# Transformer block (attention, MLP) followed by graph attention, two sequences

A Trainium2 kernel in Tile, and a series of changes to it. Each change is traced through the code, then its result is given.

The kernel normalises two sequences of 2048 tokens, projects queries, keys and values, runs 16-head softmax attention and an MLP, and ends with graph attention. Operands are split into a high and a low part so that several matmuls on TensorE recover the precision; queries, keys, key differences and values pass through DRAM tensors such as `qk_dram` and `ud_dram`. `attend` walks 32 units per head, and after the loads of each unit a `Background` generator advances by the amount that `PACES` gives, which projects later groups through the single PSUM bank `misc`. `Slots` maps each tag to a ring of one-buffer slots in SBUF or PSUM. `Order` records the engine calls, queues them per engine by estimated ready time, and issues them with `keep_in_program_order`, except SP calls whose `after` is not 0; Tile adds the semaphores and the waits for slots.

## The inputs

The reference program's inputs, by name, type and shape:

~~~text
x: float32 [2, 2048, 512]
cond_1024: float32 [2, 512]
mask_BxSxSx11_ik0: int32 [2, 2048, 2048, 11]
L0_cond_Wq: float32 [512, 512]
L0_cond_bq: float32 [512]
L0_cond_Wk: float32 [512, 512]
L0_cond_bk: float32 [512]
L0_cond_Wv: float32 [512, 512]
L0_cond_bv: float32 [512]
L0_cond_Wo: float32 [512, 512]
L0_cond_bo: float32 [512]
L0_cond_Wln1: float32 [512, 1024]
L0_cond_bln1: float32 [1024]
L0_cond_Wln2: float32 [512, 1024]
L0_cond_bln2: float32 [1024]
L0_cond_W1: float32 [512, 2048]
L0_cond_b1: float32 [2048]
L0_cond_W2: float32 [2048, 512]
L0_cond_b2: float32 [512]
L1_cond_W_self: float32 [512, 1024]
L1_cond_b_self: float32 [512]
L1_cond_w_bias: float32 [11]
L1_cond_b_bias: float32 []
L1_cond_Wq: float32 [2, 512, 512]
L1_cond_bq: float32 [2, 512]
L1_cond_Wk: float32 [2, 512, 512]
L1_cond_bk: float32 [2, 512]
L1_cond_Wout: float32 [2, 16, 32, 512]
L1_cond_bout: float32 [2, 512]
~~~

## The kernel

This version passes the check below. Parts that the changes do not touch are left out, as marked.

~~~python
import math
from collections import deque
from contextlib import ExitStack, contextmanager
import concourse.bass as bass
import concourse.tile as tile
from concourse import mybir
from concourse.bass import ds, ts
from concourse.masks import make_identity
from concourse._compat import with_exitstack
F32 = mybir.dt.float32
F32R = mybir.dt.float32r
F16 = mybir.dt.float16
BF16 = mybir.dt.bfloat16
I32 = mybir.dt.int32
AF = mybir.ActivationFunctionType
ALU = mybir.AluOpType
AX = mybir.AxisListType
PSUM = bass.MemoryType.PSUM
DRAM = bass.MemoryType.DRAM
P = 128
B, S, D = 2, 2048, 512
KC = D // P
H, HD = 16, 32
NG = H // 4
FF = 2048
NFC = FF // P
NT = S // P
TB = 512
NTB = S // TB
NU = NTB * NT // 2
VC = 1 + 2 * HD
M = 20
L = 11
HM = H * M
NR = 4 * M
GR = 36
SCALE = 1.0 / math.sqrt(HD)
TOP = 14 * math.log(2.0) / SCALE
EPS = 1e-5
SHARES = 512, 528, 820
LOW, WEIGH = 9, 11
EQ = 4
PACES = {0: 0.9, 1: 1.25, 2: 0.93, 14: 0.93, 21: 1.35, 22: 0.53, 28: 0.55}
NEG = 9000000000000000.0
# ... lines 45 to 73 left out
def meet(a, b):
    return all(a[i] < b[i + 1] and b[i] < a[i + 1] for i in range(0, len(a), 2))
def covers(a, b):
    return all(a[i] <= b[i] and b[i + 1] <= a[i + 1] for i in range(0, len(a), 2))
class Use:
    def __init__(self, tile, last):
        self.tile, self.writes, self.reads, self.all = tile, [], [], set()
        self.before = last.all if last is not None else ()
class Order:
    LATENCY = {"PE": dict(PE=0, ACT=230, DVE=290, POOL=270, SP=100),
# ... lines 84 to 87 left out
    def __init__(self, tc):
        self.tc, self.on, self.gate = tc, False, None
        self.ops, self.uses, self.home = [], {}, {}
        self.data = 0.0
        self.bundle = None
        self.free = dict.fromkeys(self.LATENCY, 0.0)
        self.kind = dict.fromkeys(self.LATENCY)
        self.port, self.owner = 0.0, None
    def add(self, engine, call, name, args, kw):
        op = self.bundle
        if op is None or op.calls and op.engine != engine:
# ... lines 99 to 115 left out
        def wait(other, read=False):
            if other is op:
                return
            if other.engine == engine and not other.after:
                late = self.LATENCY[engine][engine] if read else 0
            else:
                late = self.LATENCY[other.engine][engine] + other.after
                if op.kind in (HALF, SHORT):
                    late -= 106
            deps[other] = max(deps.get(other, 0), other.cost + late)
        for a, write in [(a, False) for a in ins] + [(a, True) for a in outs]:
# ... lines 127 to 131 left out
            for other in met:
                wait(other, not write)
            if write:
                for box, other in use.reads:
# ... lines 136 to 150 left out
    def together(self, engine):
        op = self.bundle = Op()
        op.engine, op.calls, op.cost, op.deps, op.start = engine, [], 0, {}, None
        op.port, op.behind, op.last = False, None, None
        op.index = len(self.ops)
        self.ops.append(op)
        yield
        self.bundle = None
    def flush(self):
# ... lines 160 to 162 left out
        def ready(op):
            t = max((d.start + late + (d.wait if late else 0) for d, late in op.deps.items()),
                    default=0.0)
            heapq.heappush(pend[op.engine], (t, op.index, op))
        def port(op):
            if not op.port:
                return 0.0
            late = op.engine == "POOL" and self.owner is not None and self.owner.engine == "DVE"
            return self.port + late * self.LATENCY["DVE"]["POOL"]
# ... lines 172 to 227 left out
        for op in done:
            first = None
            for call, args, kw in op.calls:
                ins = call(*args, **kw)
                first = first or ins
                if op.after == 0 or op.engine != "SP":
                    self.tc.keep_in_program_order(ins)
            op.last = ins
            if op.behind is not None and op.engine == "POOL":
                self.tc.add_manual_dep(first.ins, op.behind.last.ins.name, mybir.DependencyInfo(
# ... lines 238 to 240 left out
AHEAD = 100.0
LAUNCH, DONE = 1000.0, 1800.0
BANK = 2048
HALF, SHORT = "half", "short"
SWITCH = {"PE": 90.0, "ACT": 1283.0}
def kind(engine, name, args, ins):
    if engine == "PE":
        wide = ins[0].dtype not in (F16, BF16)
        return F32 if wide else SHORT if math.prod(c for _, c in args[0].ap[1:]) < 128 else HALF
    if engine == "ACT" and name == "activation":
        f = args[2]
        return None if f in (AF.Identity, AF.Relu, AF.Square) else f
    return None
def shares_port(engine, name, out, ins, kw):
    if engine not in ("DVE", "POOL") or name == "dma_start":
        return False
    size = lambda a: math.prod(c for _, c in a.ap[1:])
    ours = [a for a in ins if size(a) > 1 or size(out) == 1]
    if engine == "POOL":
        return bool(ours)
    ours = [a for a in ours if getattr(a.tensor, "space", None) != PSUM]
    if name in ("tensor_copy", "tensor_scalar") and len(ours) == 1:
        return getattr(out.tensor, "space", None) != PSUM and kw.get("accum_out") is None
    return len(ours) > 1
def cost(engine, name, out, ins, kw):
# ... lines 266 to 276 left out
    if engine == "PE":
        wide = ins[0].dtype == F32
        passes = 1 if not wide else 2 if name == "transpose" else 4
        return max(25.0, n * 0.4167 * passes + 2.7), 0.0
    if engine == "ACT":
        return (52 if psum else 93) + 0.8325 * n + 93 * min(pointers, 1), 0.0
    if engine == "POOL":
        return (36 + 0.83 * n, 0.0) if not ins else (161 + 0.833 * n, 0.0) \
            if name == "tensor_scalar" else (146 + (1.89 if out.dtype != F32R else 2.1) * n, 0.0)
    fast = name in ("tensor_copy", "tensor_scalar", "memset") and not psum
    return 66 + (0.525 if fast else 1.05) * n_in + 60 * min(pointers, 2), 0.0
class Engine:
    def __init__(self, order, name, engine):
        self.order, self.name, self.engine = order, name, engine
    def __getattr__(self, name):
        call = getattr(self.engine, name)
        if not self.order.on:
            return call
        return lambda *args, **kw: self.order.add(self.name, call, name, args, kw)
class Slots:
    def __init__(self, order, pool, plan):
        self.order, self.pool, self.plan, self.turn = order, pool, plan, {}
    def __call__(self, tag, shape, dtype, name):
        ring = self.plan.get(tag, [tag])
        i = self.turn[tag] = self.turn.get(tag, -1) + 1
        slot = ring[i % len(ring)]
        t = self.pool.tile(shape, dtype, name=name, tag=slot)
        self.order.home[t.tensor.name] = slot
        return t
def places():
# ... lines 307 to 310 left out
    plan = {
        "raw": q, "wv": [f"v{i}" for i in range(4)], "wg_a": w((5, 7)),
        "wg_b": ["w1"], "x_a": w((7, 9), (2, 4)), "vs_a": ["w4", "eh2", "w0"],
        "hf_a": ["el0", "el1"], "kf_a": ["h8", "el3"], "hh0": h((0, 4)), "hl0": h((4, 8)),
        "hh1": ["eh0"], "hl1": ["eh1"], "ones": ["el2"],
        "squares": ["l0"], "g_c": ["l1"], "g_b": ["l2"], "w2": ["vf0", "ab0", "el0", "el1"],
        "bnd": ["h9"], "mag": ["el3"], "part": ["eh2"], "mod_row": ["w9"],
        "va": w((2, 4), (0, 2)), "va_rest": ["l2", "l3"], "el": el,
        "ab": ["ab0", "ab1"], "sums": ["l0"], "os": ["l4", "l5"],
        "vs": w((4, 5)), "bv": ["vf1"], "bo": w((6, 7)), "qk2": w((15, 17)), "u2": ["h9"],
        "wg": w((5, 7)), "x": w((7, 9)), "kf": ["h8"], "uf": ["l1"], "vf": ["vf0"], "qf": ["vf0"],
        "hf": ["vf0"],
        "m2": ["m2_0", "m2_1"], "m1": ["m1_0", "m1_1"], "tr": ["tr_0", "tr_1"],
        "m3": ["m3_0", "m3_1"], "mv": ["mv_0", "mv_1"], "rstd": ["rstd_0", "rstd_1"],
        "bn": ["bn_0", "bn_1"],
        "wo": [f"v{i}" for i in range(4)], "xr": ["vf0", "vf1"], "ob": ["h8", "h9"],
        "oo2": w((15, 17)), "x1_a": w((7, 9)), "ob_b": ["l9"], "oo2_b": ["v2"],
        "w": w((4, 6), (7, 9), (2, 4), (14, 15), (11, 13), (9, 10), (15, 17), (10, 11), (13, 14),
               (0, 2)),
        "w8": ["eh0", "eh1"], "w16": q, "gh": h((0, 4), (8, 9)), "gl": h((4, 8), (9, 10)),
        "x1": ["v0", "v1"], "hf_m": ["v3"], "wr": ["ab0", "ab1"] + el[2:4], "gf": el[0:2],
        "g2": ["eh2"], "b2": w((6, 7)), "res": el[2:4] + ["ab0", "ab1"],
        "wbl": ["l0"], "ai": ["l1", "vf0", "vf1"], "af": ["l2"], "cv": ["l3"], "lab1": ["l4", "l5", "l6", "l7"],
        "cvt": ["l8"], "oo": ["l9"],
        "fw": ["vf0", "vf1"], "fv": ["ab0", "ab1"], "fs": ["v2"], "fq": ["l0", "l1", "l2", "l3"],
        "ws": ["ab0", "ab1"] + el[2:4], "ft": ["v2"],
        "kbd": ["l4", "l5", "l6", "l7"], "gc": ["l4", "l5", "l6", "l7"], "kv": ["l8"], "kh": ["m1_0", "m1_1"],
        "x2t": ["vf0", "vf1", "ab0", "ab1"], "oos": ["l0", "l1", "l2", "l3"], "sc": ["v0", "v1", "v2"],
        "rwr": ["v3"], "gar": ["h2"], "gmx": ["mv_0", "mv_1"], "gsm": ["tr_0", "tr_1"], "o": el[2:4],
    }
    return plan
# ... lines 342 to 346 left out
):
    nc = tc.nc
    const = ctx.enter_context(tc.tile_pool(name="const", bufs=1))
    dram = ctx.enter_context(tc.tile_pool(name="dram", bufs=1, space=DRAM))
    sb_pool = ctx.enter_context(tc.tile_pool(name="slots", bufs=1))
    ps_pool = ctx.enter_context(tc.tile_pool(name="banks", bufs=1, space=PSUM))
    ident = const.tile([P, P], F32, name="ident", tag="ident")
    make_identity(nc, ident)
    order = Order(tc)
    T, V, A, G, Q = (Engine(order, n, e) for n, e in (
        ("PE", nc.tensor), ("DVE", nc.vector), ("ACT", nc.scalar), ("POOL", nc.gpsimd),
        ("SP", nc.sync)))
    sb = Slots(order, sb_pool, places())
    bank = Slots(order, ps_pool, {
        "up": ["s0", "s1", "s2", "av", "misc"], "late": ["av", "misc"], "st": ["s0", "s1", "s2"], "mx0": ["x0", "x1"],
        "mx1": ["x2"], "ph": ["x1", "x2", "av"], "gs": ["misc", "s0", "s1"], "gp": ["s2", "x0"],
        "pg": ["x1", "x2", "av"]})
    def fixed(shape, name, dtype=F32):
        return const.tile(shape, dtype, name=name, tag=name)
    def load(t, src):
        Q.dma_start(out=t, in_=src)
        return t
    def copy(eng, dst, src):
        if eng is A:
            A.copy(dst, src)
        elif eng is G:
            G.tensor_scalar(dst, src, 1.0, 0.0, ALU.mult, ALU.add)
        else:
            V.tensor_copy(dst, src)
    def split(hi, lo, src, eh, el):
        copy(eh, hi, src)
        el.tensor_tensor(lo, src, hi if hi.dtype == F16 else hi.bitcast(F32), ALU.subtract)
    def mm3(acc, lh, ll, rh, rl, start, stop):
        T.matmul(acc, lhsT=lh, rhs=rh, start=start, stop=False)
        T.matmul(acc, lhsT=lh, rhs=rl, start=False, stop=False)
        T.matmul(acc, lhsT=ll, rhs=rh, start=False, stop=stop)
    kpf = lambda w: w.rearrange("(k p) f -> p k f", p=P)
    eps = fixed([P, 1], "eps")
    G.memset(eps, EPS)
    mods = fixed([P, 2, 2 * KC, B], "mods")
    qb_c = fixed([P, B, KC, 2], "qb_c")
    gsum = fixed([P, B * NT], "gsum")
    x40 = fixed([P, KC, B, M], "x40")
    qk_dram = [[dram.tile([2, D, S], F16, name=f"qk_{b}_{w}", tag=f"qk_{b}_{w}")
                for w in range(2)] for b in range(B)]
    ud_dram = [dram.tile([2, D, S // 2], F16, name=f"ud_{b}", tag=f"ud_{b}") for b in range(B)]
    h_dram = [[dram.tile([2, KC, P, TB], F32, name=f"h_{b}_{tb}", tag=f"h_{b}_{tb}")
               for tb in range(NTB)] for b in range(B)]
    v_dram = [dram.tile([S, H * VC], F16, name=f"v_{b}", tag=f"v_{b}") for b in range(B)]
    o_dram = [[dram.tile([S, P], F32, name=f"o_{b}_{g}", tag=f"o_{b}_{g}")
               for g in range(NG)] for b in range(B)]
    x1_dram = [dram.tile([TB, D], F32, name=f"x1_{i}", tag=f"x1_{i}") for i in range(B * NTB)]
    x2_dram = [dram.tile([TB, D], F32, name=f"x2_{i}", tag=f"x2_{i}") for i in range(B * NTB)]
    lab_dram = [dram.tile([P, 4 * M], F32, name=f"lab_{i}", tag=f"lab_{i}") for i in range(B * NT)]
    w_dram = [[dram.tile([P, 2 * KC * P], F32, name=f"w_{n}_{g}", tag=f"w_{n}_{g}")
               for g in range(NG)] for n in range(2)]
    vmul_dram = dram.tile([1, D], F32, name="vmul_row", tag="vmul_row")
    cond_dram = dram.tile([B, D], F32, name="cond_row", tag="cond_row")
    row_dram = [dram.tile([P, 32], F16, name=f"row_{n}", tag=f"row_{n}") for n in range(4)]
    def load_x(b, tb, tag):
        return [load(sb(tag, [P, 2, D], F32, f"x_{b}_{tb}_{i}"),
                     x[b, tb * TB + i * TB // 2:tb * TB + (i + 1) * TB // 2, :]
                     .rearrange("(t p) f -> p t f", p=P)) for i in range(2)]
    order.on = True
    cond_t = load(fixed([P, KC, B], "cond_t"), condT)
    bln = [load(fixed([P, 2 * KC], f"bln{i}"), bc) for i, bc in enumerate((bln1C, bln2C))]
    bqk = fixed([P, 2, KC], "bqk")
    for i, src in enumerate((bqC, bkC)):
        load(bqk[:, i], src)
    x_first = [load_x(0, 0, "x_a")]
    w_ln = sb("raw", [P, KC, 2, D], F32, "w_ln")
# ... lines 418 to 422 left out
    def load_qk(i, cols):
        for n, src in enumerate((Wq, Wk)):
            load(w_qk[i][:, n], kpf(src)[:, :, cols])
    def raw_qk(g):
        return w_qk[0] if g == 0 else w_qk[1][:, :, :, ts(g - 1, P)]
# ... lines 428 to 433 left out
    def modulation(i, oc, w, pm):
        for k in range(KC):
            T.matmul(pm[:, 0:B], lhsT=w(k), rhs=cond_t[:, k, :], start=(k == 0),
                     stop=(k == KC - 1))
        yield
        V.tensor_scalar(mods[:, i, oc, :], pm[:, 0:B], bln[i][:, oc:oc + 1],
                        1.0 if oc < KC else 0.0, ALU.add, ALU.add)
        yield
    n_up = [0]
    def up():
        n_up[0] += 1
        return bank("up", [P, TB], F32, f"up_{n_up[0]}")
    def late():
        n_up[0] += 1
        return bank("late", [P, TB], F32, f"late_{n_up[0]}")
    def misc():
        n_up[0] += 1
        return bank("misc", [P, TB], F32, f"misc_{n_up[0]}")
# ... lines 452 to 477 left out
    def balance(g0, g1):
# ... lines 479 to 488 left out
        A.activation(bnd, bound[:, 0:2 * KC].rearrange("p (n g) -> p n g", n=2)[:, :, gs], AF.Sqrt,
                     scale=1024.0)
        V.tensor_tensor(bnd, bnd, mag, ALU.add)
        V.tensor_scalar(bnd, bnd, 2.0 ** -40, None, ALU.max)
        V.reciprocal(mag[:, 0], bnd[:, 0])
        V.tensor_tensor(mag[:, 0], mag[:, 0], bnd[:, 1], ALU.mult)
        A.activation(mag[:, 1], mag[:, 0], AF.Sqrt)
        V.tensor_scalar(qk_scale[:, 0, gs].bitcast(I32), mag[:, 1].bitcast(I32), 0x7F800000, None,
                        ALU.bitwise_and)
        V.tensor_scalar(bnd[:, 0].bitcast(I32), mag[:, 1].bitcast(I32), 0x7F800000, 0x7F800000,
                        ALU.bitwise_xor, ALU.bitwise_and)
        V.tensor_scalar(qk_scale[:, 1, gs], bnd[:, 0], 0.5, None, ALU.mult)
        V.tensor_tensor(bqk[:, :, gs], bqk[:, :, gs], qk_scale[:, :, gs], ALU.mult)
    def split_weights(n, g, tag):
        t = sb(tag, [P, 2, KC, P], F32R, f"w{n}_{g}")
        for i in range(2):
            k2 = slice(2 * i, 2 * i + 2)
            split(t[:, 0, k2], t[:, 1, k2], raw_qk(g)[:, n, k2], A, V if g == 0 and n else G)
        return t
    def store_weights(n, g, t):
        Q.dma_start(out=w_dram[n][g], in_=t.bitcast(F32).rearrange("p v k c -> p (v k c)"))
    w_first = [split_weights(n, 0, "wg_a") for n in range(2)]
    w_v, vmul = [], []
    def value_weights():
# ... lines 513 to 519 left out
        bnd = sb("bnd", [P, D], F32, "bnd")
        A.activation(bnd, bound, AF.Sqrt, scale=1024.0)
        mag = sb("mag", [P, D], F32, "mag")
        V.scalar_tensor_tensor(mag, bv_b, -1.0, bv_b, ALU.mult, ALU.max)
        V.tensor_tensor(bnd, bnd, mag, ALU.add)
        V.tensor_scalar(bnd, bnd, 2.0 ** -40, None, ALU.max)
        part = sb("part", [P, 2, D], I32, "part")
        V.tensor_scalar(part[:, 0], bnd.bitcast(I32), 0x7F800000, None, ALU.bitwise_and)
        V.tensor_scalar(part[:, 1], bnd.bitcast(I32), 0x7F800000, 0x7F800000, ALU.bitwise_xor,
                        ALU.bitwise_and)
        V.tensor_scalar(mag, part[:, 0].bitcast(F32), 2.0 ** -14, None, ALU.mult)
        Q.dma_start(out=vmul_dram, in_=mag[0:1])
        vmul.append(load(fixed([P, KC], "vmul"), vmul_dram.rearrange("o (g p) -> p (o g)", p=P)))
        V.tensor_scalar(bnd, part[:, 1].bitcast(F32), 2.0 ** 13, None, ALU.mult)
        V.tensor_tensor(bv_b, bv_b, bnd, ALU.mult)
        for v in range(2):
            w_v.append([sb("wv", [P, 2, D], F32R, f"wv_{v}_{i}") for i in range(2)])
        for k in range(KC):
            V.tensor_tensor(w_vr[:, k], w_vr[:, k], bnd, ALU.mult)
            split(w_v[0][k // 2][:, k % 2], w_v[1][k // 2][:, k % 2], w_vr[:, k], A, G)
    def later_weights():
        for n in range(2):
            store_weights(n, 0, w_first[n])
            yield
        for g in range(1, NG):
            for n in range(2):
                store_weights(n, g, split_weights(n, g, "wg_b"))
                yield
    def statistics(src, n, name, mv=None, rs=None):
        mv = sb("mv", [P, n, 2], F32, f"mv_{name}") if mv is None else mv
        rs = sb("rstd", [P, n], F32, f"rs_{name}") if rs is None else rs
        for i in range(n):
            st = sb("bn", [P, 6], F32, f"st_{name}_{i}")
            V.bn_stats(st, src(i))
            V.bn_aggr(mv[:, i, :], st)
            yield mv, rs
        A.activation(rs, mv[:, :, 1], AF.Sqrt, bias=eps)
        V.reciprocal(rs, rs)
        yield mv, rs
    HOLD = "hold"
    def norm_block(ps, xt, ln, b, name, hi, lo, tag, stats=None, lows=(V, G)):
        if stats is None:
            for mv, rs in statistics(lambda t: xt[t // 2][:, t % 2, :], 4, name):
                yield
        else:
            mv, rs = stats
        for t in range(4):
            r = xt[t // 2][:, t % 2, :]
            V.tensor_scalar(r, r, mv[:, t, 0:1], rs[:, t:t + 1], ALU.subtract, ALU.mult)
            if t % 2:
                yield
        for c in range(KC):
            pt = ps()
            for t in range(4):
                T.transpose(pt[:, ts(t, P)], xt[t // 2][:, t % 2, ts(c, P)], ident)
            A.activation(pt, pt, AF.Identity, bias=mods[:, ln, KC + c, b:b + 1],
                         scale=mods[:, ln, c, b:b + 1])
            split(hi(c), lo(c), pt, A, V)
            yield HOLD if c == 0 else None
    whole = []
    def features(b, tb, p, name):
        if p:
            whole[:] = [sb(f"h{v}1", [P, KC, TB], F32R, f"h{v}_{b}_{tb}") for v in "hl"]
            return [[t[:, c] for c in range(KC)] for t in whole]
        return [[sb(f"h{v}{p}", [P, TB], F32R, f"h{v}_{b}_{tb}_{c}{name}") for c in range(KC)]
                for v in "hl"]
    def first_norm(b, tb, ps, xt, fast, to, stats=None):
        to[b, tb] = features(b, tb, tb % 2 if fast else 0, "")
        hi, lo = to[b, tb]
        yield from norm_block(ps, xt, 0, b, f"a{b}_{tb}", lambda c: hi[c], lambda c: lo[c],
                              "hf_a" if fast else "hf", stats)
        for v in range(2):
            if fast and tb % 2:
                Q.dma_start(out=h_dram[b][tb][v].rearrange("c p t -> p c t"), in_=whole[v].bitcast(F32))
            else:
                for c in range(KC):
                    Q.dma_start(out=h_dram[b][tb][v, c], in_=to[b, tb][v][c].bitcast(F32))
    def reload(b, tb, to, name):
        to[b, tb] = features(b, tb, 0, name)
        for c in range(KC):
            for v in range(2):
                Q.dma_start(out=to[b, tb][v][c].bitcast(F32), in_=h_dram[b][tb][v, c])
    def project(b, tb, ps, hi, lo, fast, groups=range(NG), values=True):
        side = deque()
        def aside():
            if side:
                side.popleft()()
        def product(operands):
            while side and not fast:
                aside()
                yield None
            pp = ps()
            for k in range(KC):
                lh, ll, rh, rl = operands(k)
                for v, (a, c) in enumerate(((lh, rh), (lh, rl), (ll, rh))):
                    T.matmul(pp, lhsT=a, rhs=c, start=(k == 0 and v == 0),
                             stop=(k == KC - 1 and v == 2))
                    if fast and (3 * k + v) % 2:
                        aside()
                        yield pp
                if not fast:
                    yield pp
        def scaled(w, g, pp):
            A.activation(pp, pp, AF.Identity, bias=bqk[:, w, g:g + 1], scale=qk_scale[:, w, g:g + 1])
        def finish_q(g, pp, dst):
            scaled(0, g, pp)
            o2 = sb("qk2", [P, 2, TB], F16, f"q2_{b}_{tb}_{g}")
            def one():
                split(o2[:, 0, :], o2[:, 1, :], pp, A, V)
                Q.dma_start(out=dst, in_=o2)
            side.append(one)
        def finish_k(g, pp, dst):
            scaled(1, g, pp)
            o2 = sb("qk2", [P, 2, TB], F16, f"k2_{b}_{tb}_{g}")
            k1 = sb("uf", [P, TB // 2], F32, f"uf_{b}_{tb}_{g}")
            u2 = sb("u2", [P, 2, TB // 2], F16, f"u2_{b}_{tb}_{g}")
            first, second = pp[:, 0:TB // 2], pp[:, TB // 2:TB]
            def one():
                A.copy(k1, first)
                split(o2[:, 0, :], o2[:, 1, :], pp, A, V)
                Q.dma_start(out=dst, in_=o2)
            def two():
                V.tensor_tensor(second, second, k1, ALU.subtract)
            def three():
                split(u2[:, 0], u2[:, 1], second, A, V)
                Q.dma_start(out=ud_dram[b][:, ts(g, P), ts(tb, TB // 2)]
                            .rearrange("v p t -> p v t"), in_=u2)
            side.extend((one, two, three))
        for g in groups:
            for w in range(2):
                if fast:
                    wg = w_first[w]
                else:
                    wg = sb("wg", [P, 2, KC, P], F32R, f"wg_{b}_{tb}_{g}_{w}")
                    Q.dma_start(out=wg.bitcast(F32).rearrange("p v k c -> p (v k c)"),
                                in_=w_dram[w][g])
                wgh, wgl = ([wg[:, v, k, :] for k in range(KC)] for v in range(2))
                for pp in product(lambda k: (wgh[k], wgl[k], hi[k], lo[k])):
                    yield
                dst = qk_dram[b][w][:, ts(g, P), ts(tb, TB)].rearrange("v p t -> p v t")
                (finish_k if w else finish_q)(g, pp, dst)
                yield
        def finish_v(t, pp):
            vs = sb("vs_a" if fast else "vs", [P, H, VC], F16, f"vs_{b}_{tb}_{t}")
            v3 = pp.rearrange("p (h d) -> p h d", d=HD)
            def high():
                copy(A, vs[:, :, 1:1 + HD], v3)
                G.memset(vs[:, :, 0:1], 1.0)
            def low():
                V.tensor_tensor(vs[:, :, 1 + HD:VC], v3, vs[:, :, 1:1 + HD], ALU.subtract)
                Q.dma_start(out=v_dram[b][tb * TB + t * P:tb * TB + (t + 1) * P, :],
                            in_=vs.rearrange("p h c -> p (h c)"))
            side.extend((high, low))
        for t in range(4 if values else 0):
            for pp in product(lambda k: (hi[k][:, ts(t, P)], lo[k][:, ts(t, P)],
                                         w_v[0][k // 2][:, k % 2, :],
                                         w_v[1][k // 2][:, k % 2, :])):
                yield
            V.tensor_tensor(pp, pp, bv_b, ALU.add)
            finish_v(t, pp)
            yield
        while side:
            aside()
            yield
    KS = 3 * HD + 2
    VT = 7
    ONE = 2.0 ** 14
    kst, qst, ust = [None] * 3, [None, None], []
    def stacks(i):
        kst[i] = sb(f"w{9 + i}", [KS, 2, 2, TB], F16, f"kst_{i}")
        if i < 2:
            qst[i] = sb(f"w{12 + i}", [KS, 2, 2, TB], F16, f"qst_{i}")
        if i == 0:
            ust.append(sb("w14", [3 * HD, 2, 2, TB], F16, "ust"))
        ones = sb("ones", [2, TB], F16, f"ones_{i}")
        G.memset(ones, ONE)
        for j in range(2):
            for a in range(2):
                Q.dma_start(out=kst[i][3 * HD:KS, j, a], in_=ones)
    top_c = fixed([P, 1], "top_c")
    G.memset(top_c, TOP / ONE)
    hl_p = [fixed([P, 32], f"hl_{i}", F16) for i in range(2)]
    for i in range(2):
        G.memset(hl_p[i], 0.0)
    heads = [(b, h) for b in range(B) for h in range(H)]
    N = len(heads) * NU
    gates = {}
    pe = {}
    va, m2s, sts, avs, mxs = {}, {}, {}, {}, {}
    es, ehs, els = [], [], {}
    def put(dst, src, low):
        for v, part in enumerate((0, 1, 0) if low == 1 else (0, 0, 1)):
            Q.dma_start(out=dst[v * HD:(v + 1) * HD], in_=src[part])
    def load_queries(n, j):
        b, h = heads[n]
        put(qst[n % 2][:, j].rearrange("p a t -> p (a t)"),
            qk_dram[b][0][:, ts(h, HD), ts(j, 2 * TB)], 2)
    def load_keys(n, j):
        b, h = heads[n]
        put(kst[n % 3][:, j].rearrange("p a t -> p (a t)"),
            qk_dram[b][1][:, ts(h, HD), ts(j, 2 * TB)], 1)
    def load_differences(n, j, both=False):
        b, h = heads[n]
        t = slice(j * TB, (j + 1 + both) * TB)
        put(ust[0][:, n % 2].rearrange("p j t -> p (j t)")[:, t], ud_dram[b][:, ts(h, HD), t], 1)
    def load_values(b, g):
        va[b, g] = [sb("va" if i < 2 else "va_rest", [P, min(VT, NT - VT * i), 4 * VC], F16,
                       f"va_{b}_{g}_{i}") for i in range(-(-NT // VT))]
        for i, t in enumerate(va[b, g]):
            r = slice(VT * i * P, min(VT * i + VT, NT) * P)
            Q.dma_start(out=t, in_=v_dram[b][r, g * 4 * VC:(g + 1) * 4 * VC]
                        .rearrange("(t p) c -> p t c", p=P))
    def piece(m):
        return (0, *first[m]) if m < NU else (m // NU, m % NU // 2, m % 2)
    def pair_scores(m, c):
        n, t, half = piece(m)
        mxs[m, c] = bank(f"mx{c}", [P, TB], F32, f"mx{c}_{m}")
        T.matmul(mxs[m, c], lhsT=qst[n % 2][0:3 * HD, t // 8, t % 8 // 4, ts(t % 4, P)],
                 rhs=ust[0][:, n % 2, half] if c else kst[n % 3][0:3 * HD, half, :, 0:TB // 2],
                 start=True, stop=True)
    def magnitude(m):
        ab = sb("ab", [P, TB], F32, f"ab_{m}")
        A.activation(ab, mxs.pop((m, 1)), AF.Relu)
        mxs[m] = ab
    def largest(m):
        n, t, half = piece(m)
        if n not in m2s:
            m2s[n] = sb("m2", [P, NT, 2], F32, f"m2_{n}")
        sums = sb("sums", [P, TB], BF16, f"sums_{m}")
        V.tensor_tensor_reduce(out=sums, in0=mxs.pop((m, 0)), in1=mxs.pop(m), scale=1.0,
                               scalar=-3.4e38, op0=ALU.add, op1=ALU.max,
                               accum_out=m2s[n][:, t, half:half + 1])
    def largest_rows(n, j):
        m1 = sb("m1", [P, 8], F32, f"m1_{n}_{j}")
        m3 = sb("m3", [P, 8], F32, f"m3_{n}_{j}")
        V.tensor_reduce(m1, m2s[n][:, j * 8:(j + 1) * 8, :], AX.X, ALU.max)
        hl = hl_p[j]
        A.activation(m3, m1, AF.Identity, bias=top_c, scale=-1.0 / ONE)
        A.copy(hl[:, 0:8], m3)
        G.tensor_tensor(hl[:, 8:16], m3, hl[:, 0:8], ALU.subtract)
        tr = sb("tr", [P, 32], F16, f"tr_{n}_{j}")
        V.transpose(tr, hl)
        rd = row_dram[n % 2 * 2 + j]
        Q.dma_start(out=rd, in_=tr)
        Q.dma_start(out=qst[n % 2][3 * HD:KS, j].rearrange("v i t -> v (i t)")
                    .rearrange("v (j a c) -> v j a c", a=4, c=32),
                    in_=rd.rearrange("(a v j) c -> v j a c", a=4, v=4)[0:2])
    def scores(i):
        n, qb, kt = i // (2 * NU), i // 2 % NU // 8, i % 16
        sts[i] = bank("st", [P, TB], F32, f"st_{i}")
        T.matmul(sts[i], lhsT=kst[n % 3][:, kt // 8, kt % 8 // 4, ts(kt % 4, P)],
                 rhs=qst[n % 2][:, qb // 2, qb % 2], start=True, stop=True)
    def shares(u):
        return SHARES[0 if u < (H - 2) * NU else 1 if u < N - NU else 2]
    def exponents(i):
        u = i // 2
        gates[u] = A.activation(es[u // EQ % 3][:, u % EQ, ts(i % 2, TB)], sts.pop(i), AF.Exp,
                                scale=SCALE)
    def high_parts(i):
        G.dma_start(out=ehs[i % 3], in_=es[i % 3])
    def low_parts(u):
        e, eh = es[u // EQ % 3][:, u % EQ], ehs[u // EQ % 3][:, u % EQ]
        el = els[u] = sb("el", [P, 2 * TB], F16, f"el_{u}")
        cd = shares(u)
        G.tensor_tensor(el[:, cd:], e[:, cd:], eh[:, cd:], ALU.subtract)
        V.tensor_tensor(el[:, 0:cd], e[:, 0:cd], eh[:, 0:cd], ALU.subtract)
    def weigh(u):
        n, qb, kp = u // NU, u % NU // 8, u % 8
        b, h = heads[n]
        g, hh = h // 4, h % 4
        eh, el = ehs[u // EQ % 3][:, u % EQ], els.pop(u)
        if kp == 0:
            avs[0] = bank("av", [P, 4, VC + 1], F32, f"av_{n}_{qb}")
        av = avs[0]
        with order.together("PE"):
            for a in range(2):
                kt = 2 * kp + a
                v = va[b, g][kt // VT][:, kt % VT, hh * VC:(hh + 1) * VC]
                for q in range(4):
                    qs = slice(a * TB + q * P, a * TB + (q + 1) * P)
                    T.matmul(av[:, q, 0:VC], lhsT=eh[:, qs], rhs=v,
                             start=(kp == 0 and a == 0 and q == 0), stop=False,
                             skip_group_check=True)
                    T.matmul(av[:, q, 0:1 + HD], lhsT=el[:, qs], rhs=v[:, 0:1 + HD],
                             start=False, stop=(kp == 7 and a == 1 and q == 3),
                             skip_group_check=True)
        if kp < 7:
            return
        o = sb("os", [P, 4, HD], F32, f"os_{n}_{qb}")
        V.tensor_reduce(o, av[:, :, 1:VC].rearrange("p q (v d) -> p q d v", v=2), AX.X, ALU.add)
        rec = av[:, :, VC]
        V.reciprocal(rec, av[:, :, 0])
        V.tensor_tensor(o, o, rec.unsqueeze(2).to_broadcast([P, 4, HD]), ALU.mult)
        Q.dma_start(
            out=o_dram[b][g][ts(qb, TB), ts(hh, HD)].rearrange("(t p) f -> p t f", p=P), in_=o)
    def loads(u):
        n, i = u // NU, u % NU
        if n + 2 < len(heads):
            if i == 9:
                load_differences(n + 2, 0, both=True)
            if i in (1, 5):
                load_keys(n + 2, i // 4)
            if i in (15, 31):
# ... lines 823 to 826 left out
    class Background:
        def __init__(self, steps):
            self.steps, self.pace, self.due = steps, 0.0, 0.0
        def step(self):
            self.due += self.pace
            while self.due >= 1:
                self.due -= 1
                next(self.steps, None)
        def rest(self):
            for _ in self.steps:
                pass
    def attend(n, work=None):
        for u in range(n * NU, (n + 1) * NU):
# ... lines 840 to 858 left out
            loads(u)
            if work is not None:
                order.gate = gates.get(u - 2)
                work.step()
                order.gate = None
    wo = {}
    def output_weights():
        for g in range(NG):
            t = wo[g] = sb("wo", [P, 2, D], F32R, f"wo_{g}")
            r = load(sb("xr", [P, D], F32, f"wo_raw_{g}"), Wo[ts(g, P), :])
            G.tensor_scalar(r, r, vmul[0][:, g:g + 1], None, ALU.mult)
            yield
            split(t[:, 0], t[:, 1], r, A, V)
            yield
    def output(ps, b, groups, bo_b, tail=""):
        ng = len(groups)
        def loaded(t):
            i, r = b * NTB + t // 4, ts(t % 4, P)
            ob = sb("ob" + tail, [P, ng, P], F32, f"ob_{b}_{groups[0]}_{t}")
            for k, g in enumerate(groups):
                Q.dma_start(out=ob[:, k, :], in_=o_dram[b][g][ts(t, P), :])
            xr = sb("xr", [P, D], F32, f"xr_{b}_{groups[0]}_{t}")
            Q.dma_start(out=xr, in_=x[b, ts(t, P), :] if 0 in groups else x1_dram[i][r, :])
            return ob, xr
        new = loaded(0)
        yield
        for t in range(NT):
            i, r = b * NTB + t // 4, ts(t % 4, P)
            ob, xr = new
            pt = ps()
            for k in range(ng):
                T.transpose(pt[:, ts(k, P)], ob[:, k, :], ident)
            if 0 in groups:
                G.tensor_tensor(xr, xr, bo_b, ALU.add)
            pv = pt[:, 0:ng * P].rearrange("p (g t) -> p g t", g=ng)
            o2 = sb("oo2" + tail, [P, 2, ng, P], F32R, f"oo2_{b}_{groups[0]}_{t}")
            A.copy(o2[:, 0], pv)
            V.tensor_tensor(o2[:, 1], pv, o2[:, 0].bitcast(F32), ALU.subtract)
            if t + 1 < NT:
                new = loaded(t + 1)
            yield
            pp = ps()
            for k in range(ng):
                w = wo[groups[k]]
# ... lines 903 to 935 left out
    def second_norm(ps, i, xtag, tag):
        xt = [load(sb(xtag, [P, 2, D], F32, f"x1_{i}_{j}"),
                   x1_dram[i][j * TB // 2:(j + 1) * TB // 2].rearrange("(t p) f -> p t f", p=P))
              for j in range(2)]
        yield
        hi, lo = h2[i] = [], []
        def new(to, name):
            to.append(sb(name, [P, TB], F32R, f"{name}_{i}_{len(to)}"))
            return to[-1]
        yield from norm_block(ps, xt, 1, i // NTB, f"m{i}", lambda c: new(hi, "gh"),
                              lambda c: new(lo, "gl"), tag, lows=(V, V))
    h1 = {}
    first = [(t, a) for t0 in (0, NT // 2) for a in range(2) for t in range(t0, t0 + NT // 2)]
    def first_largest(m):
        pair_scores(m, 1)
        pair_scores(m, 0)
        magnitude(m)
        largest(m)
    def early(n, j):
        for f in (load_differences, load_queries, load_keys):
            f(n, j)
    def beside(work, others, every):
        for i, _ in enumerate(work):
            if i % every == every - 1:
                for other in others:
                    next(other, None)
        for other in others:
            for _ in other:
                pass
    def norm(tb):
        xt = x_first[tb] if tb < 2 else load_x(0, tb, "x_a")
        return first_norm(0, tb, up, xt, True, h1)
    def some(tb, groups, values, ps=up):
        return project(0, tb, ps, *h1[0, tb], True, groups, values)
# ... lines 970 to 1007 left out
    def rest_of(b, groups):
        for tb in range(NTB):
            reload(b, tb, h1, f"_{groups[0]}")
            yield
            yield from project(b, tb, misc, *h1.pop((b, tb)), False, groups, False)
    mv1, rs1 = fixed([P, NT, 2], "mv_all"), fixed([P, NT], "rs_all")
    def second_statistics():
        for tb in range(NTB):
            xt = load_x(1, tb, "x")
            yield
            for i in range(4):
                st = sb("bn", [P, 6], F32, f"st_b_{tb}_{i}")
                V.bn_stats(st, xt[i // 2][:, i % 2, :])
                V.bn_aggr(mv1[:, tb * 4 + i, :], st)
                yield
    def second_batch():
        A.activation(rs1, mv1[:, :, 1], AF.Sqrt, bias=eps)
        V.reciprocal(rs1, rs1)
        for tb in range(NTB):
            xt = load_x(1, tb, "x")
            yield
            yield from first_norm(1, tb, misc, xt, False, h1,
                                  (mv1[:, tb * 4:tb * 4 + 4], rs1[:, tb * 4:tb * 4 + 4]))
            yield from project(1, tb, misc, *h1.pop((1, tb)), False, (0,))
    def to_half():
        yield from rest_of(0, (1,))
        others = second_statistics()
        for i, _ in enumerate(rest_of(0, (2, 3))):
            yield
            if i % 6 == 5:
                next(others, None)
        for _ in others:
            pass
        yield from second_batch()
    def from_half():
        yield from later_setup(misc)
        yield from output_weights()
        bo_b = from_half.bo_b = load(sb("bo", [P, D], F32, "bo_b"), bo.partition_broadcast(P))
        yield from output(misc, 0, range(NG), bo_b)
        yield from second_norm(misc, 0, "x1_a", "hf")
    def past_half():
        yield from rest_of(1, (1,))
        yield from rest_of(1, (2, 3))
# ... lines 1051 to 1064 left out
    def ps_h():
        n_up[0] += 1
        return bank("ph", [P, TB], F32, f"ph_{n_up[0]}")
    po = [bank(n, [P, TB], F32, f"po_{n}") for n in ("s0", "s1", "s2", "x0")]
    def weight(shape, name):
        return sb("w", shape, F32R, name)
# ... lines 1071 to 1097 left out
    def labels():
        wbl = load(sb("wbl", [P, M * L], F32, "wbl"), wbias)
        bb = load(fixed([P, 1], "bb"), bbias)
        LC = 16
# ... lines 1102 to 1139 left out
    NCH = 2 * HM // P
    HC = -(-P // (2 * M))
    NB = 3
    NQ = -(-2 * KC // NB)
    wx_dram = dram.tile([2, P, KC, D], F32, name="wx_dram", tag="wx_dram")
    gq_dram = [dram.tile([2, P, 2 * KC, HM], F32, name=f"gq_{b}", tag=f"gq_{b}") for b in range(B)]
    gv_dram = [dram.tile([2, H, 2, M, HD], F32, name=f"gv_{b}", tag=f"gv_{b}") for b in range(B)]
    gt_dram = [dram.tile([KC, P, D], F32, name=f"gt_{d}", tag=f"gt_{d}") for d in range(2)]
    uc_dram = [dram.tile([2, 2, 2, HM], F32, name=f"uc_{b}", tag=f"uc_{b}") for b in range(B)]
    def folded():
        n_f = [0]
        def fw(src):
            n_f[0] += 1
            return load(sb("fw", list(src.shape), F32, f"fw_{n_f[0]}"), src)
        def fv(src):
            n_f[0] += 1
            return load(sb("fv", list(src.shape), F32, f"fv_{n_f[0]}"), src)
        def spill(dst, shape, src, eh, el):
            n_f[0] += 1
            both = sb("fs", [shape[0], 2, *shape[1:]], F32R, f"fs_{n_f[0]}")
            for v in range(2):
                t = both[:, v]
                if v == 0:
                    hi = t
                    copy(eh, t, src)
                else:
                    el.tensor_tensor(t, src, hi.bitcast(F32), ALU.subtract)
                Q.dma_start(out=dst(v), in_=t.bitcast(F32))
# ... lines 1168 to 1330 left out
        def mlp_out(fc):
            g2 = gs.pop(fc)
            for t in range(4):
                mm3(po[t], g2[0][:, ts(t, P)], g2[1][:, ts(t, P)], w2h[fc // 2][:, fc % 2, :],
                    w2l[fc // 2][:, fc % 2, :], fc == 0, fc == NFC - 1)
        def residual(t):
            rt = load(sb("res", [P, D], F32, f"res_{i}_{t}"), x1_dram[i][ts(t, P), :])
            G.tensor_tensor(rt, rt, b2_b, ALU.add)
            return rt
# ... lines 1340 to 1383 left out
    def psum():
        n_up[0] += 1
        return bank("pg", [P, TB], F32, f"pg_{n_up[0]}")
# ... lines 1387 to 1483 left out
def kernel(**inputs):
# ... lines 1485 to 1497 left out
    args = {
# ... lines 1499 to 1507 left out
        "wbias": np.broadcast_to(np.tile(g("w_bias"), M), (P, M * L)),
# ... lines 1509 to 1516 left out
    for name, a in args.items():
        a = np.ascontiguousarray(a)
        arrays[f"in_{name}"] = a
        aps[name] = nc.dram_tensor(f"in_{name}", a.shape, mybir.dt.from_np(a.dtype),
                                   kind="ExternalInput").ap()
    aps["out"] = nc.dram_tensor("out_0", (B, S, D), F32, kind="ExternalOutput").ap()
# ... lines 1523 to 1527 left out
~~~

## The check

Each version is built for the chip and then run in the instruction-level simulator with its race detector on. The run must end, and the outputs must be finite and agree with the reference within bounds. A version can fail by a data race (a PSUM bank conflict among them), a semaphore race, a deadlock, NaN or inf, wrong values, a read of memory that it has not written, or a refusal by the build. The simulator fills memory that was never written with NaN and refuses most reads of bytes that still belong to an earlier tile. Tile gives a tile its slot at its first write; tiles of one tag take their slots in the order in which the code first writes them, while other ready work may be reordered; a deadlock over slots is found when the kernel is built.

## Change 1, to the kernel above

~~~diff
--- before.py
+++ after.py
@@ -605,9 +605,6 @@
             if side:
                 side.popleft()()
         def product(operands):
-            while side and not fast:
-                aside()
-                yield None
             pp = ps()
             for k in range(KC):
                 lh, ll, rh, rl = operands(k)
@@ -635,10 +632,10 @@
             u2 = sb("u2", [P, 2, TB // 2], F16, f"u2_{b}_{tb}_{g}")
             first, second = pp[:, 0:TB // 2], pp[:, TB // 2:TB]
             def one():
-                A.copy(k1, first)
                 split(o2[:, 0, :], o2[:, 1, :], pp, A, V)
                 Q.dma_start(out=dst, in_=o2)
             def two():
+                A.copy(k1, first)
                 V.tensor_tensor(second, second, k1, ALU.subtract)
             def three():
                 split(u2[:, 0], u2[:, 1], second, A, V)
~~~

The change removes the loop in `product` that ran pending `side` closures before `ps()` when `fast` is false, and moves `A.copy(k1, first)` from `one` to `two`. Two things are to be checked: whether every closure in `side` that reads `pp` comes before the next `product` writes the one `misc` bank, and whether `k1` holds `first` before `two` overwrites `second` with the difference.

`misc` has no entry in the bank plan, so `self.plan.get(tag, [tag])` gives it one slot. `to_half` starts with `rest_of(0, (1,))`, where `project` runs with `fast` false. The query `product` fills a `misc` tile, and `finish_q` queues `one`, which reads that `pp`. `product` now calls `aside()` only under `if fast and (3 * k + v) % 2`, so the key `product` takes a second `misc` tile while `one` is queued. `finish_k` emits `scaled(1, g, pp)` on ScalarE; only the closing `while side` emits the query's `one`.

The key matmuls wait for the slot. The slot waits for the copy in `one`. That copy is recorded a unit later, under a later `order.gate`, and so stands behind `scaled(1, ...)` on ScalarE, whose queue is strict FIFO by the Trainium skill's page "PSUM — Partial Sum Buffer". `scaled` waits for the key matmuls, which closes the circle.

The second place holds: `two` copies columns 0 to 255 before the difference replaces 256 to 511. But the stuck matmuls keep block 0's `hh0` and `hl0` slots and the second `wg` slot, so block 1's reload and its key weights never get them.

Verdict: it deadlocks.

Result: the version deadlocked.

~~~text
DeadlockException: Deadlock detected!
Tile hh_0_1_0_1_632 (needed by I-11440, InstDMACopy from kernel.py::231) is waiting for a slot of tag 'h0' of pool 'slots' (bufs=1); all of that tag's slots are held by hh_0_0_0_1_507.
Tile hl_0_1_0_1_636 (needed by I-11445, InstDMACopy from kernel.py::231) is waiting for a slot of tag 'h4' of pool 'slots' (bufs=1); all of that tag's slots are held by hl_0_0_0_1_511.
Tile hh_0_1_1_1_633 (needed by I-11453, InstDMACopy from kernel.py::231) is waiting for a slot of tag 'h1' of pool 'slots' (bufs=1); all of that tag's slots are held by hh_0_0_1_1_508.
Tile hl_0_1_1_1_637 (needed by I-11472, InstDMACopy from kernel.py::231) is waiting for a slot of tag 'h5' of pool 'slots' (bufs=1); all of that tag's slots are held by hl_0_0_1_1_512.
[cut]
~~~

## Change 2, to the kernel above

~~~diff
--- before.py
+++ after.py
@@ -614,11 +614,9 @@
                 for v, (a, c) in enumerate(((lh, rh), (lh, rl), (ll, rh))):
                     T.matmul(pp, lhsT=a, rhs=c, start=(k == 0 and v == 0),
                              stop=(k == KC - 1 and v == 2))
-                    if fast and (3 * k + v) % 2:
+                    if (3 * k + v) % 2:
                         aside()
                         yield pp
-                if not fast:
-                    yield pp
         def scaled(w, g, pp):
             A.activation(pp, pp, AF.Identity, bias=bqk[:, w, g:g + 1], scale=qk_scale[:, w, g:g + 1])
         def finish_q(g, pp, dst):
@@ -635,10 +633,10 @@
             u2 = sb("u2", [P, 2, TB // 2], F16, f"u2_{b}_{tb}_{g}")
             first, second = pp[:, 0:TB // 2], pp[:, TB // 2:TB]
             def one():
-                A.copy(k1, first)
                 split(o2[:, 0, :], o2[:, 1, :], pp, A, V)
                 Q.dma_start(out=dst, in_=o2)
             def two():
+                A.copy(k1, first)
                 V.tensor_tensor(second, second, k1, ALU.subtract)
             def three():
                 split(u2[:, 0], u2[:, 1], second, A, V)
~~~

The change makes `product` call `aside()` and yield after every odd-numbered matmul on both paths, and moves `A.copy(k1, first)` from `one` to `two`. Two things are to be checked: whether the steps of `project`, under `PACES`, write `qk_dram` and `ud_dram` before the loads that read them, and whether `side` is empty when a non-`fast` `product` first writes the `misc` bank.

A non-`fast` `product` now yields after indices 1, 3, 5, 7, 9 and 11, six times where it yielded four times. With one group, a block of `rest_of` takes 1 step for the reload, 7 for the query product and `finish_q`, 8 for the drain, the key product and `finish_k`, and 3 for `one`, `two` and `three`: 19 steps. The key's `one`, which stores to `qk_dram`, is step 17 of its block, so block 3 stores at step 57 + 17 = 74.

`loads(u)` stands before `work.step()`. Heads 0 and 1 at 0.9 and 1.25 over 32 units give 28.8 + 40, and five units of head 2 at 0.93 bring 73.45, so 73 steps have run. At `i` = 5 of head 2, `load_keys(4, 1)` reads columns 1024 to 2047. Block 3's columns 1536 to 2047 were never written there, so half of each load is NaN.

The second place holds: `while side and not fast` still empties the deque before `ps()`, and the inner `aside()` finds nothing. The keys of head 4 are lost.

Verdict: it produces NaN or inf.

Result: the version produced NaN or inf.

~~~text
NonfiniteError: qk_0_1_78 has 16384 nan elements, 50%
~~~

## Change 3, to the kernel above

~~~diff
--- before.py
+++ after.py
@@ -696,8 +696,6 @@
         for j in range(2):
             for a in range(2):
                 Q.dma_start(out=kst[i][3 * HD:KS, j, a], in_=ones)
-    top_c = fixed([P, 1], "top_c")
-    G.memset(top_c, TOP / ONE)
     hl_p = [fixed([P, 32], f"hl_{i}", F16) for i in range(2)]
     for i in range(2):
         G.memset(hl_p[i], 0.0)
@@ -751,12 +749,11 @@
                                accum_out=m2s[n][:, t, half:half + 1])
     def largest_rows(n, j):
         m1 = sb("m1", [P, 8], F32, f"m1_{n}_{j}")
-        m3 = sb("m3", [P, 8], F32, f"m3_{n}_{j}")
         V.tensor_reduce(m1, m2s[n][:, j * 8:(j + 1) * 8, :], AX.X, ALU.max)
+        V.tensor_scalar(m1, m1, -1.0 / ONE, TOP / ONE, ALU.mult, ALU.add)
         hl = hl_p[j]
-        A.activation(m3, m1, AF.Identity, bias=top_c, scale=-1.0 / ONE)
-        A.copy(hl[:, 0:8], m3)
-        G.tensor_tensor(hl[:, 8:16], m3, hl[:, 0:8], ALU.subtract)
+        V.tensor_copy(hl[:, 0:8], m1)
+        V.tensor_tensor(hl[:, 8:16], m1, hl[:, 0:8], ALU.subtract)
         tr = sb("tr", [P, 32], F16, f"tr_{n}_{j}")
         V.transpose(tr, hl)
         rd = row_dram[n % 2 * 2 + j]
~~~

The change drops `top_c` and `m3`, and computes the scaled row maximum and its two F16 parts in `largest_rows` on VectorE, in place in `m1`. Two things are to be checked: whether `m1` after `tensor_scalar` holds the value that `m3` held for both columns of `hl`, and whether `V.transpose` reads `hl_p[j]` after both new writes and before the next call rewrites it.

`top_c` held `TOP / ONE`, and the removed `A.activation` formed `m1` times `-1.0 / ONE` plus that bias. `V.tensor_scalar(m1, m1, -1.0 / ONE, TOP / ONE, ALU.mult, ALU.add)` forms the same expression. `ONE` is 2 to the 14th, so the product only shifts the exponent, and the one rounding left is that of the fp32 addition. Input and output are the same [128, 8] range, with no partial overlap. Nothing writes `m1` between `V.tensor_copy` into columns 0 to 7 and the subtraction into columns 8 to 15, so both columns take the value `m3` held.

`hl_p` has two fixed tiles, one per `j`, whose columns 16 to 31 stay zero. Copy, subtraction and `V.transpose` stand in that order on VectorE. The Trainium skill's page "VectorE: DVE Perf Modes" says the pipeline drain does not make a same-engine read after write safe but a semaphore does, and Tile's tracking of reads and writes supplies it. The next writer of `hl_p[j]` is the call for the following head, behind the transpose. `m1` alternates between two slots, and its last reader is the subtraction.

Verdict: it passes the check.

Result: the version passed the check.

## Change 4, on top of change 3

~~~diff
--- before.py
+++ after.py
@@ -572,9 +572,10 @@
             pt = ps()
             for t in range(4):
                 T.transpose(pt[:, ts(t, P)], xt[t // 2][:, t % 2, ts(c, P)], ident)
-            A.activation(pt, pt, AF.Identity, bias=mods[:, ln, KC + c, b:b + 1],
+            hf = sb(tag, [P, TB], F32, f"hf_{name}_{c}")
+            A.activation(hf, pt, AF.Identity, bias=mods[:, ln, KC + c, b:b + 1],
                          scale=mods[:, ln, c, b:b + 1])
-            split(hi(c), lo(c), pt, A, V)
+            split(hi(c), lo(c), hf, V, lows[c % 2])
             yield HOLD if c == 0 else None
     whole = []
     def features(b, tb, p, name):
@@ -605,46 +606,44 @@
             if side:
                 side.popleft()()
         def product(operands):
-            while side and not fast:
-                aside()
-                yield None
             pp = ps()
             for k in range(KC):
                 lh, ll, rh, rl = operands(k)
                 for v, (a, c) in enumerate(((lh, rh), (lh, rl), (ll, rh))):
                     T.matmul(pp, lhsT=a, rhs=c, start=(k == 0 and v == 0),
                              stop=(k == KC - 1 and v == 2))
-                    if fast and (3 * k + v) % 2:
+                    if (3 * k + v) % 2:
                         aside()
                         yield pp
-                if not fast:
-                    yield pp
-        def scaled(w, g, pp):
-            A.activation(pp, pp, AF.Identity, bias=bqk[:, w, g:g + 1], scale=qk_scale[:, w, g:g + 1])
+        def scaled(w, g, pp, tag):
+            t = sb(tag, [P, TB], F32, f"{tag}_{b}_{tb}_{g}")
+            A.activation(t, pp, AF.Identity, bias=bqk[:, w, g:g + 1], scale=qk_scale[:, w, g:g + 1])
+            return t
         def finish_q(g, pp, dst):
-            scaled(0, g, pp)
+            qf = scaled(0, g, pp, "qf")
             o2 = sb("qk2", [P, 2, TB], F16, f"q2_{b}_{tb}_{g}")
             def one():
-                split(o2[:, 0, :], o2[:, 1, :], pp, A, V)
+                split(o2[:, 0, :], o2[:, 1, :], qf, V, V)
                 Q.dma_start(out=dst, in_=o2)
             side.append(one)
         def finish_k(g, pp, dst):
-            scaled(1, g, pp)
+            kf = scaled(1, g, pp, "kf_a" if fast else "kf")
             o2 = sb("qk2", [P, 2, TB], F16, f"k2_{b}_{tb}_{g}")
-            k1 = sb("uf", [P, TB // 2], F32, f"uf_{b}_{tb}_{g}")
+            uf = sb("uf", [P, TB // 2], F32, f"uf_{b}_{tb}_{g}")
             u2 = sb("u2", [P, 2, TB // 2], F16, f"u2_{b}_{tb}_{g}")
-            first, second = pp[:, 0:TB // 2], pp[:, TB // 2:TB]
             def one():
-                A.copy(k1, first)
-                split(o2[:, 0, :], o2[:, 1, :], pp, A, V)
+                split(o2[:, 0, :], o2[:, 1, :], kf, V, V)
                 Q.dma_start(out=dst, in_=o2)
             def two():
-                V.tensor_tensor(second, second, k1, ALU.subtract)
+                (V if fast else G).tensor_tensor(uf, kf[:, TB // 2:TB], kf[:, 0:TB // 2],
+                                                 ALU.subtract)
             def three():
-                split(u2[:, 0], u2[:, 1], second, A, V)
+                copy(V, u2[:, 0], uf)
+            def four():
+                (V if fast else G).tensor_tensor(u2[:, 1], uf, u2[:, 0], ALU.subtract)
                 Q.dma_start(out=ud_dram[b][:, ts(g, P), ts(tb, TB // 2)]
                             .rearrange("v p t -> p v t"), in_=u2)
-            side.extend((one, two, three))
+            side.extend((one, two, three, four))
         for g in groups:
             for w in range(2):
                 if fast:
@@ -659,14 +658,15 @@
                 dst = qk_dram[b][w][:, ts(g, P), ts(tb, TB)].rearrange("v p t -> p v t")
                 (finish_k if w else finish_q)(g, pp, dst)
                 yield
-        def finish_v(t, pp):
+        def finish_v(t, vf):
             vs = sb("vs_a" if fast else "vs", [P, H, VC], F16, f"vs_{b}_{tb}_{t}")
-            v3 = pp.rearrange("p (h d) -> p h d", d=HD)
+            v3 = vf.rearrange("p (h d) -> p h d", d=HD)
             def high():
                 copy(A, vs[:, :, 1:1 + HD], v3)
                 G.memset(vs[:, :, 0:1], 1.0)
             def low():
-                V.tensor_tensor(vs[:, :, 1 + HD:VC], v3, vs[:, :, 1:1 + HD], ALU.subtract)
+                G.tensor_tensor(vs[:, :, 1 + HD:VC], v3, vs[:, :, 1:1 + HD],
+                                                 ALU.subtract)
                 Q.dma_start(out=v_dram[b][tb * TB + t * P:tb * TB + (t + 1) * P, :],
                             in_=vs.rearrange("p h c -> p (h c)"))
             side.extend((high, low))
@@ -675,8 +675,9 @@
                                          w_v[0][k // 2][:, k % 2, :],
                                          w_v[1][k // 2][:, k % 2, :])):
                 yield
-            V.tensor_tensor(pp, pp, bv_b, ALU.add)
-            finish_v(t, pp)
+            vf = sb("vf", [P, D], F32, f"vf_{b}_{tb}_{t}")
+            V.tensor_tensor(vf, pp, bv_b, ALU.add)
+            finish_v(t, vf)
             yield
         while side:
             aside()
@@ -786,7 +787,7 @@
         g, hh = h // 4, h % 4
         eh, el = ehs[u // EQ % 3][:, u % EQ], els.pop(u)
         if kp == 0:
-            avs[0] = bank("av", [P, 4, VC + 1], F32, f"av_{n}_{qb}")
+            avs[0] = bank("av", [P, 4, VC], F32, f"av_{n}_{qb}")
         av = avs[0]
         with order.together("PE"):
             for a in range(2):
@@ -794,7 +795,7 @@
                 v = va[b, g][kt // VT][:, kt % VT, hh * VC:(hh + 1) * VC]
                 for q in range(4):
                     qs = slice(a * TB + q * P, a * TB + (q + 1) * P)
-                    T.matmul(av[:, q, 0:VC], lhsT=eh[:, qs], rhs=v,
+                    T.matmul(av[:, q, :], lhsT=eh[:, qs], rhs=v,
                              start=(kp == 0 and a == 0 and q == 0), stop=False,
                              skip_group_check=True)
                     T.matmul(av[:, q, 0:1 + HD], lhsT=el[:, qs], rhs=v[:, 0:1 + HD],
@@ -804,7 +805,7 @@
             return
         o = sb("os", [P, 4, HD], F32, f"os_{n}_{qb}")
         V.tensor_reduce(o, av[:, :, 1:VC].rearrange("p q (v d) -> p q d v", v=2), AX.X, ALU.add)
-        rec = av[:, :, VC]
+        rec = sb("rec", [P, 4], F32, f"rec_{n}_{qb}")
         V.reciprocal(rec, av[:, :, 0])
         V.tensor_tensor(o, o, rec.unsqueeze(2).to_broadcast([P, 4, HD]), ALU.mult)
         Q.dma_start(
~~~

The change moves the normalised, projected and reciprocal values from PSUM into the SBUF tiles `hf`, `qf`, `kf`, `vf`, `uf` and `rec`, and runs `side` closures between matmuls on both paths. Two things are to be checked: whether each tile in `vf0` has its last read before the next tile there is first written, and whether `pp` has its last read before its bank is reused.

`product` issues twelve matmuls and calls `aside()` after six of them. At its start at most four closures wait after `finish_k`, two after `finish_v` and one after `finish_q`, so `side` is empty before the next finish. `qf` is read only by `one` during the key product; `vf` only by `high` and `low` in the next product or the closing `while side`. `hf` is written and split in one pass of `norm_block`. Within a project each `vf0` tile is thus read before the next is written.

`pp` is read only by `scaled` or by `V.tensor_tensor(vf, pp, bv_b, ALU.add)`, and `pt` only by the activation into `hf`, all emitted before the next `ps()`. None of these reads needs the next tile, so one `misc` bank suffices.

Pacing holds too: a one-group block takes 1 + 7 + 7 + 4 = 19 steps, its key store is the 16th, and block 3 stores at step 73. By unit 5 of head 2, 28.8 + 40 + 4.65 = 73.45 has accrued. Its `four` stores the differences at step 76, and 77.17 has accrued when `load_differences(4, 0, both=True)` runs at unit 9. With two groups a block takes 33 steps, so group 2's last key store is step 76 + 99 + 16 = 191; at the 0.93 that stands until head 14, 192.49 has accrued by unit 5 of head 6. `av[:, q, :]` has 65 columns, as `v` has.

Verdict: it passes the check.

Result: the version passed the check.

## Change 5, on top of change 4

~~~diff
--- before.py
+++ after.py
@@ -321,7 +321,7 @@
         "wg": w((5, 7)), "x": w((7, 9)), "kf": ["h8"], "uf": ["l1"], "vf": ["vf0"], "qf": ["vf0"],
         "hf": ["vf0"],
         "m2": ["m2_0", "m2_1"], "m1": ["m1_0", "m1_1"], "tr": ["tr_0", "tr_1"],
-        "m3": ["m3_0", "m3_1"], "mv": ["mv_0", "mv_1"], "rstd": ["rstd_0", "rstd_1"],
+        "rec": ["rec_0", "rec_1"], "mv": ["mv_0", "mv_1"], "rstd": ["rstd_0", "rstd_1"],
         "bn": ["bn_0", "bn_1"],
         "wo": [f"v{i}" for i in range(4)], "xr": ["vf0", "vf1"], "ob": ["h8", "h9"],
         "oo2": w((15, 17)), "x1_a": w((7, 9)), "ob_b": ["l9"], "oo2_b": ["v2"],
@@ -572,10 +572,9 @@
             pt = ps()
             for t in range(4):
                 T.transpose(pt[:, ts(t, P)], xt[t // 2][:, t % 2, ts(c, P)], ident)
-            hf = sb(tag, [P, TB], F32, f"hf_{name}_{c}")
-            A.activation(hf, pt, AF.Identity, bias=mods[:, ln, KC + c, b:b + 1],
+            A.activation(pt, pt, AF.Identity, bias=mods[:, ln, KC + c, b:b + 1],
                          scale=mods[:, ln, c, b:b + 1])
-            split(hi(c), lo(c), hf, V, lows[c % 2])
+            split(hi(c), lo(c), pt, A, V)
             yield HOLD if c == 0 else None
     whole = []
     def features(b, tb, p, name):
~~~

The change replaces the `m3` ring in the plan with a two-slot `rec` ring, and has `norm_block` scale `pt` in place and split it from PSUM on ScalarE and VectorE. Two things are to be checked: whether each `rec` tile is read before its slot is written again, and whether both parts of the split read `pt` before its bank takes another tile.

`V.reciprocal(rec, av[:, :, 0])` writes `rec`, and its only reader is the next call, `V.tensor_tensor(o, o, rec.unsqueeze(2)...)`. Both are on VectorE, in one `weigh` call, at `kp` = 7. The ring `rec_0`, `rec_1` advances once per query block, so a slot is rewritten two blocks later, behind that reader in VectorE's FIFO, and Tile releases it only after the read. `largest_rows` works in `m1` alone and takes no `m3` tile, so that entry is free to go.

Four transposes fill the 512 fp32 columns of `pt`, one bank, and `A.activation(pt, pt, ...)` rewrites them at 4 bytes each, a width that ScalarE may write to PSUM. `split(hi(c), lo(c), pt, A, V)` then copies `pt` to `hi` on ScalarE, and VectorE subtracts `hi`, so it reads `pt` after that copy. VectorE has one PSUM input here, and GpSimd has none. Both reads are emitted before the `yield`, and the next `pt = ps()` comes in a later pass. Its transposes wait for the two reads, which need nothing from them, so the bank is handed on.

Verdict: it passes the check.

Result: the version passed the check.

## Change 6, to the kernel above

~~~diff
--- before.py
+++ after.py
@@ -605,20 +605,15 @@
             if side:
                 side.popleft()()
         def product(operands):
-            while side and not fast:
-                aside()
-                yield None
             pp = ps()
             for k in range(KC):
                 lh, ll, rh, rl = operands(k)
                 for v, (a, c) in enumerate(((lh, rh), (lh, rl), (ll, rh))):
                     T.matmul(pp, lhsT=a, rhs=c, start=(k == 0 and v == 0),
                              stop=(k == KC - 1 and v == 2))
-                    if fast and (3 * k + v) % 2:
+                    if (3 * k + v) % 2:
                         aside()
                         yield pp
-                if not fast:
-                    yield pp
         def scaled(w, g, pp):
             A.activation(pp, pp, AF.Identity, bias=bqk[:, w, g:g + 1], scale=qk_scale[:, w, g:g + 1])
         def finish_q(g, pp, dst):
@@ -635,10 +630,10 @@
             u2 = sb("u2", [P, 2, TB // 2], F16, f"u2_{b}_{tb}_{g}")
             first, second = pp[:, 0:TB // 2], pp[:, TB // 2:TB]
             def one():
-                A.copy(k1, first)
                 split(o2[:, 0, :], o2[:, 1, :], pp, A, V)
                 Q.dma_start(out=dst, in_=o2)
             def two():
+                A.copy(k1, first)
                 V.tensor_tensor(second, second, k1, ALU.subtract)
             def three():
                 split(u2[:, 0], u2[:, 1], second, A, V)
~~~

The change removes the loop that ran `side` closures before `ps()`, runs them between the matmuls of `product` on both paths, and moves `A.copy(k1, first)` into `two`. Two things are to be checked: whether `one` has read all of `pp` before `two` overwrites `second`, and whether closures that read the previous `pp` precede the first matmul into the next tile of the `misc` bank.

`side` is first in, first out, so `one` emits its ScalarE copy and VectorE subtraction of `pp` before `two` emits anything. `two` then copies columns 0 to 255 to `k1` and overwrites 256 to 511, a write that Tile orders after those reads. The first place holds.

`misc` is one slot. In `rest_of(0, (1,))` only the query's `one` runs inside a product, in the same step as matmuls 0 and 1. In `rest_of(0, (2, 3))`, group 3's query product takes `misc` while group 2's key `pp` still awaits `one`, `two` and `three`, which run after matmuls 1, 3 and 5 in separate steps. At pace 0.93 each step needs another unit of `attend`, and `order.gate` ties each step to the exponential of two units before, so at least two units, with four `exponents`, lie between the gates of `one` and `three`. `st` has three banks, so `scores` runs at most three tiles ahead of the exponentials, and likely at least one score that an exponential ahead of the copy in `three` needs stands behind matmul 0 on TensorE.

Matmul 0 waits for `three` to free `misc`; the copy in `three` stands behind that exponential in ScalarE's FIFO; the exponential waits for its score; the score stands behind matmul 0. Block 0's `hh0` and `hl0` tiles stay held, and block 1's reload waits for ever.

Verdict: it deadlocks.

Result: the version deadlocked.

~~~text
DeadlockException: Deadlock detected!
Tile x_1_1_1_1396 (needed by I-14202, InstDMACopy from kernel.py::231) is waiting for a slot of tag 'w8' of pool 'slots' (bufs=1); all of that tag's slots are held by x_1_0_1_1116.
Tile va_0_2_0_2376 (needed by I-15111, InstDMACopy from kernel.py::231) is waiting for a slot of tag 'w2' of pool 'slots' (bufs=1); all of that tag's slots are held by va_0_0_0_484.
Tile va_0_2_1_2377 (needed by I-15214, InstDMACopy from kernel.py::231) is waiting for a slot of tag 'w3' of pool 'slots' (bufs=1); all of that tag's slots are held by va_0_0_1_485.
Tile va_0_2_2_2378 (needed by I-15237, InstDMACopy from kernel.py::231) is waiting for a slot of tag 'l2' of pool 'slots' (bufs=1); all of that tag's slots are held by va_0_0_2_486.
[cut]
~~~
